# A change to a kernel

A Trainium2 kernel in raw Bass. Each change is traced through the code before it is run; then its result is given, and at the end why.

## The inputs

From the reference program:

~~~python
kernel_name = 'mk_seq_postln_d1_jaxref_r4_667b9b'
~~~

The reference program's inputs, by name, type and shape:

~~~text
L0_attn_hidden_states: float32 [4, 2048, 256]
L0_attn_Wq: float32 [256, 256]
L0_attn_Wk: float32 [256, 256]
L0_attn_Wv: float32 [256, 256]
L0_attn_Wb: float32 [4, 256]
L0_attn_conv_q: float32 [256, 4]
L0_attn_conv_k: float32 [256, 4]
L0_attn_conv_v: float32 [256, 4]
L0_attn_fir_s: float32 [4, 64, 3]
L0_attn_fir_m: float32 [4, 64, 15]
L0_attn_fir_l: float32 [4, 64, 63]
L0_attn_gate_w: float32 [4, 5, 256]
L0_attn_gate_b: float32 [4, 5]
L0_attn_log_temp: float32 [4, 1]
L0_attn_eps_param: float32 [4, 1]
L0_attn_norm_w: float32 [64]
L0_attn_Wo: float32 [256, 256]
L0_ffn_w1_w: float32 [1024, 256]
L0_ffn_w1_s: float32 [1024]
L0_ffn_w2_w: float32 [1024, 256]
L0_ffn_w2_s: float32 [1024]
L0_ffn_h1_w: float32 [1024, 1024]
L0_ffn_h1_s: float32 [1024]
L0_ffn_h2_w: float32 [1024, 1024]
L0_ffn_h2_s: float32 [1024]
L0_ffn_w3_w: float32 [256, 1024]
L0_ffn_w3_s: float32 [256]
~~~

## The kernel

This version passes the check below. Parts that the changes do not touch are left out, as marked.

~~~python
import concourse.bass as bass
from concourse import mybir
from contextlib import ExitStack
f32 = mybir.dt.float32
f32r = mybir.dt.float32r
i32 = mybir.dt.int32
ALU = mybir.AluOpType
ACT = mybir.ActivationFunctionType
AX = mybir.AxisListType
P = 128
BATCH, SEQ, D, HEADS = 4, 2048, 256, 4
DK = D // HEADS
KT = D // P
STEPS = SEQ // P
TOK = BATCH * P
CONV = 4
HALO = CONV - 1
XW = P + HALO
FIRS = (3, 15, 63)
NF = len(FIRS)
WIN = 64
FIRPAD = 3 * WIN
FCH = 4
TCH = 8
NTOE = 3
SHORT = (64 + 1 - FIRS[1]) // 16 * 16
CH = 32
NQ = P // CH
BH = BATCH * KT
NS = 2 * BH
GRP = STEPS * NS
SLOTS = GRP * NQ // P
PARTS = 4
# ... lines 34 to 42 stand in the diff
NGATE = HEADS * 5
NRAW = NGATE + HEADS + HEADS
LN_EPS = 1e-5
L2_EPS = 1e-6
C_ID, C_ATT, C_SEL, C_END = 0, P, P + P // 2, P + P // 2 + 2
HALVES = (slice(0, P // 2), slice(P // 2, P))
W1, W2, H1, H2, W3 = 0, KT * HID, 2 * KT * HID, 2 * KT * HID + HT * HID, 2 * KT * HID + 2 * HT * HID
W_END = W3 + HT * D
HC = 2 * CH
GB = BATCH // 2
GK = GB * KT
GS = 2 * GK
GROUPS = 2 * STEPS
RING = 4
WCH = W_END // GROUPS
class Stage:
    def __init__(self, nc, sems):
        self.nc, self.ctx, self.sems = nc, ExitStack(), sems
    def sb(self, name, shape, dt=f32):
        return self.ctx.enter_context(self.nc.sbuf_tensor(name, shape, dt))
    def ps(self, name, shape):
        return self.ctx.enter_context(self.nc.psum_tensor(name, shape, f32))
    def sem(self, name):
        return self.sems.enter_context(self.nc.semaphore(name))
    def pair(self, name):
        return [self.sem(f"{name}{i}") for i in range(2)]
def row(ap, t):
    names = [f"a{i}" for i in range(len(ap.shape) - 1)]
# ... lines 71 to 75 left out
def blocks_in(queue, io, keep, t):
    c = t // PART_STEPS
    if c >= 2 and t % PART_STEPS == 0:
        queue.wait_ge(keep["tri_in"][c % 2], c // 2 * 16 * NQ * PART_STEPS)
    for q in range(NQ):
        first = q // 2 * PGRP + t * NS % PGRP
        queue.dma_start(keep["tri"][first:first + NS, c * PSLOTS + q % 2, :, :],
                        io["kk_s"][q * CH:q * CH + CH, t * NS:t * NS + NS, q * CH:q * CH + CH].rearrange("i n j -> n i j")
                        ).then_inc(keep["tri_in"][c % 2], 16)
def blocks_there(engine, keep, c):
    engine.wait_ge(keep["tri_in"][c % 2], (c // 2 + 1) * 16 * NQ * PART_STEPS)
class Substitution:
    def __init__(self, engine, keep, part, outer):
        self.engine, self.slots = engine, slice(part * PSLOTS, part * PSLOTS + PSLOTS)
        self.tri, self.outer = keep["tri"][:, self.slots, :, :], outer
        self.gamT, self.neg_gamT = keep["gamT"][:, self.slots, :], keep["neg_gamT"][:, self.slots, :]
    def scaled_columns(self):
        for r in range(0, CH, 8):
            g = self.neg_gamT[:, :, 0:r + 8]
            g = bass.AP(tensor=g.tensor, offset=g.offset, ap=[g.ap[0], g.ap[1], [0, 8], g.ap[2]])
            last = self.engine.tensor_tensor(self.tri[:, :, r:r + 8, 0:r + 8], self.tri[:, :, r:r + 8, 0:r + 8], g, ALU.mult)
        return last
    def products(self, j):
        return self.outer[:, 0:PSLOTS * (CH - 1 - j) * j].rearrange("p (s i c) -> p s i c", s=PSLOTS, c=j)
    def outer_product(self, j):
        row = self.tri[:, :, j, 0:j]
        row = bass.AP(tensor=row.tensor, offset=row.offset, ap=[row.ap[0], row.ap[1], [0, CH - 1 - j], row.ap[2]])
        return self.engine.tensor_tensor(self.products(j), bcast(self.tri[:, :, j + 1:CH, j], j), row, ALU.mult)
    def update(self, j):
        below = self.tri[:, :, j + 1:CH, 0:j]
        return self.engine.tensor_tensor(below, below, self.products(j), ALU.add)
    def scaled_rows(self):
        return self.engine.tensor_tensor(self.tri, self.tri, bcast(self.gamT, CH), ALU.mult)
    def zero_above(self):
        for i in range(CH - 1):
            last = self.engine.memset(self.tri[:, :, i, i + 1:CH], 0.0)
        return last
    def ones_on_diagonal(self):
        return self.engine.memset(self.tri.rearrange("p s i j -> p s (i j)")[:, :, 0:CH * CH:CH + 1], 1.0)
def project(nc, sems, io, keep):
    st = Stage(nc, sems)
    with st.ctx:
        w_qkv = st.sb("w_qkv", [P, KT, 3 * D])
        w_gate = st.sb("w_gate", [P, KT, NGATE + HEADS])
        taps = st.sb("taps", [P, 3 * KT, CONV])
        zero = st.sb("zero", [WIN, HEADS, BATCH * DK])
        xt = [st.sb(f"xt{i}", [P, KT, BATCH, XW]) for i in range(2)]
        acc = [st.sb(f"acc{i}", [P, BATCH, P]) for i in range(3)]
        yT = [st.sb(f"yT{i}", [P, 3 * KT, TOK]) for i in range(2)]
        sq = st.sb("sq", [P, KT, TOK])
        ktok = [st.sb(f"ktok{i}", [P, BATCH, D]) for i in range(2)]
        vtok = [st.sb(f"vtok{i}", [P, HEADS, BATCH, DK]) for i in range(2)]
        sqk = st.sb("sqk", [P, BATCH, D])
        NE = PART_STEPS * BATCH
        ebeta, half0, ssk0 = (st.sb(n, [P, NE, HEADS]) for n in ("ebeta", "half0", "ssk0"))
        gam0 = st.sb("gam0", [P, 2 * PART_STEPS, 2, GK])
        lg0, mx0 = st.sb("lg0", [P, NE, HEADS, 5]), st.sb("mx0", [P, NE * HEADS])
        win0, toe, prm, itemp, eps, slope = (keep[n] for n in ("win0", "toe", "prm", "itemp", "eps", "slope"))
        NT = STEPS * BATCH
        proj = [st.ps(f"proj{i}", [P, BATCH, 2 * P]) for i in range(2)]
# ... lines 136 to 142 stand in the diff
        ident, headsel = const[:, C_ID:C_ID + P], const[:, C_SEL:C_SEL + 2]
        loaded, prm_in, itemp_done, to_exp0 = (st.sem(f"p1_{n}") for n in ("loaded", "prm_in", "itemp_done", "to_exp0"))
        zeroed = st.sem("p1_zeroed")
        zero_stored = st.sem("p1_zero_stored")
        xt_ready = st.pair("p1_xt_ready")
        proj_ready, tap_done = st.sem("p1_proj_ready"), st.sem("p1_tap_done")
        conv_step, conv_done, silu_done = st.sem("p1_conv_step"), st.sem("p1_conv_done"), st.sem("p1_silu_done")
        sq_done, sqk_done, kk_summed = st.sem("p1_sq_done"), st.sem("p1_sqk_done"), st.sem("p1_kk_summed")
        kk_stored = st.pair("p1_kk_stored")
        exp0_done, gam0_link, gam0_done, gam0_turned, gam0_out = (
            st.sem(f"p1_{n}") for n in ("exp0_done", "gam0_link", "gam0_done", "gam0_turned", "gam0_out"))
        kk_ready, ktok_ready, vtok_ready, small_ready = (st.sem(f"p1_{n}_ready") for n in ("kk", "ktok", "vtok", "small"))
        kk_out, ktok_out, vtok_out, small_out = (st.sem(f"p1_{n}_out") for n in ("kk", "ktok", "vtok", "small"))
        qk_stored, k_stored, v_stored = (st.pair(f"p1_{n}_stored") for n in ("qk", "k", "v"))
        NL = 4
        CB = 3 * KT
        with nc.Block() as block:
            @block.sync
            def _(sp):
                sp.dma_start(const[:, :], io["const"]).then_inc(loaded, 16)
                sp.dma_start(w_qkv[:, :, :], io["w_qkv"]).then_inc(loaded, 16)
                sp.dma_start(w_gate[:, :, :], io["w_gate"]).then_inc(loaded, 16)
                sp.dma_start(taps[:, :, :], io["taps"]).then_inc(loaded, 16)
                src = io["prm"]
                sp.dma_start(keep["prm"][:, :], bass.AP(tensor=src.tensor, offset=0, ap=[[0, P], [1, NGATE + 2 * HEADS]])
                             ).then_inc(prm_in, 16)
                def load(t, p):
                    sp.dma_start(xt[p][:, :, :, :], row(io["xt"], t)).then_inc(xt_ready[p], 16)
                def store(t, p, more):
# ... lines 172 to 179 left out
                    sp.wait_ge(ktok_out, n)
# ... lines 181 to 194 left out
                for first in range(0, GRP, WIN):
                    for q in range(1, NQ, 2):
                        sp.dma_start(io["f_s"][first:first + WIN, q, :, :].rearrange("n i j -> n (i j)"),
                                     zero[:, :, :].rearrange("p h d -> p (h d)")).then_inc(zero_stored, 16)
                for t in range(STEPS):
                    store(t, t % 2, t + 2 < STEPS)
                for p in range(2):
                    sp.wait_ge(qk_stored[p], 8 * STEPS)
                    sp.wait_ge(k_stored[p], 8 * STEPS + 16)
                    sp.wait_ge(v_stored[p], 64 * (STEPS // 2) + 16 * (1 - p))
                sp.wait_ge(zero_stored, 16 + 16 * (GRP // WIN) * (NQ // 2))
                sp.wait_ge(prm_in, 16)
                for p in range(2):
                    sp.wait_ge(kk_stored[p], 8 * STEPS + 16)
            @block.tensor
            def _(pe):
                pe.wait_ge(loaded, 16 * NL)
                def products(t, p, cb):
                    pe.wait_ge(conv_done, t * CB + cb + 1)
                    for half in range(2):
                        for k in range(KT):
                            last = nc.tensor.matmul(
                                proj[cb % 2][:, 2 * half:2 * half + 2, 0:XW], w_qkv[:, k, cb * P:cb * P + P],
                                xt[p][:, k, 2 * half:2 * half + 2, :], start=(k == 0), stop=(k == KT - 1))
                    last.then_inc(proj_ready, 1)
                def turn(src):
                    for b in range(BATCH):
                        for hh in range(KT):
                            last = nc.tensor.transpose(tok[:, b, hh * P:hh * P + P], src(hh, b), ident)
                    return last
                def keys(t, p):
# ... lines 226 to 238 stand in the diff
                    if first:
                        pe.wait_ge(kk_out, t * 4 + 2)
                    for j in range(4):
                        s = first * 2 + j
                        b, hh = s // KT, s % KT
                        for par in range(2):
                            kt = yT[p][64 * par:64 * par + DK, KT + hh, b * P:b * P + P]
                            last = nc.tensor.matmul(side[par][:, j * P:j * P + P], kt, kt, start=True, stop=True)
                            if j == 3:
                                last.then_inc(kk_ready, 1)
                def small(t, p):
                    pe.wait_ge(kk_out, t * 4 + 4)
                    for b in range(BATCH):
                        for k in range(KT):
                            for out in HALVES:
                                nc.tensor.matmul(gates[out, b, :], xt[p][:, k, b, HALO + out.start:HALO + out.stop], w_gate[:, k, :],
                                                 start=(k == 0), stop=(k == KT - 1))
                    pe.wait_ge(sq_done, t + 1)
                    for hh in range(KT):
                        for b in range(BATCH):
                            for out in HALVES:
# ... lines 260 to 265 stand in the diff
                    turn(lambda hh, b: yT[p][:, 2 * KT + hh, b * P:b * P + P]).then_inc(vtok_ready, 1)
                after = {0: keys, 1: lambda t, p: squared(t, p, 2), 2: small, 4: values}
                def step(t, p, n, follow):
                    pe.wait_ge(xt_ready[p], n * 16 + 16)
                    for cb in range(CB):
                        products(t, p, cb)
                        if follow and cb in after:
                            after[cb](t - 1, 1 - p)
                for t in range(STEPS):
                    step(t, t % 2, t // 2, t > 0)
                for piece in after.values():
                    piece(STEPS - 1, 1)
            @block.scalar
            def _(act):
                for n in range(NTOE):
                    toeplitz(act, io, keep, n)
                act.wait_ge(prm_in, 16)
                nc.scalar.activation(itemp[:, :], prm[:, NGATE:NGATE + HEADS], ACT.Exp, scale=-1.0).then_inc(itemp_done, 1)
                act.wait_ge(loaded, 16 * NL)
                def silu(t, p, cb):
                    act.wait_ge(conv_done, t * CB + cb + 3)
                    nc.scalar.activation(yT[p][:, cb, :].rearrange("p (b n) -> p b n", b=BATCH),
                                         acc[cb % 3][:, :, :], ACT.Silu).then_inc(silu_done, 1)
                def keys_out(t, p, n):
                    c = t // PART_STEPS - 1
                    if c in range(PARTS - 1) and t % PART_STEPS == 1:
                        act.wait_ge(gam0_turned, c + 1)
                        for scale, dst in ((-1.0, keep["neg_gamT"]), (1.0, keep["gamT"])):
                            nc.scalar.activation(dst[:, c * PSLOTS:c * PSLOTS + PSLOTS, :], gam_ps.rearrange("p (q i) -> p q i", i=CH),
                                                 ACT.Copy, scale=scale).then_inc(gam0_out, 1)
                    act.wait_ge(ktok_ready, t + 1)
                    act.wait_ge(k_stored[p], n * 16 + 16)
                    act.wait_ge(sqk_done, t + 1)
                    nc.scalar.activation(ktok[p][:, :, :], tok[:, :, :], ACT.Copy).then_inc(ktok_out, 1)
                    act.wait_ge(kk_stored[p], n * 16 + 16)
                    squared_out(t, p, 0)
                def squared_out(t, p, first):
                    for g in range(first, first + 2):
                        act.wait_ge(kk_ready, t * 4 + g + 1)
                        c = g * 4
                        nc.scalar.activation(kfull[p][:, c:c + 4, :], side[g % 2][:, :].rearrange("p (s n) -> p s n", n=P),
                                             ACT.Copy).then_inc(kk_out, 1)
                def step(t, p, n, follow, fresh):
                    for cb in range(CB):
                        act.wait_ge(proj_ready, t * CB + cb + 1)
                        if cb >= 3:
                            act.wait_ge(silu_done, t * CB + cb - 2)
                        nc.scalar.activation(acc[cb % 3][:, :, :], proj[cb % 2][:, :, HALO:XW], ACT.Copy,
                                             scale=taps[:, cb, HALO:CONV]).then_inc(tap_done, 1)
                        if follow and cb == 0:
                            keys_out(t - 1, 1 - p, n)
                        if follow and cb == 1:
                            squared_out(t - 1, 1 - p, 2)
                        if cb >= 1:
                            if cb == 1 and not fresh:
                                act.wait_ge(qk_stored[p], (n + 1 - p) * 16)
                                act.wait_ge(sq_done, t - 1)
                                act.wait_ge(vtok_ready, t - 1)
                            silu(t, p, cb - 1)
                    silu(t, p, CB - 1)
                    act.wait_ge(silu_done, t * CB + CB)
                for p in range(2):
                    act.sem_inc(k_stored[p], 16)
                    act.sem_inc(kk_stored[p], 16)
                step(0, 0, 0, False, True)
                for t in range(1, STEPS):
                    step(t, t % 2, (t - 1) // 2, True, t < 2)
                    if t % PART_STEPS == 0:
                        c = t // PART_STEPS - 1
                        act.wait_ge(small_out, t + 1)
                        if c:
                            act.wait_ge(gam0_done, c)
                        nc.scalar.activation(ebeta[:, :, :], raw[:, c * NE:c * NE + NE, NGATE:NGATE + HEADS], ACT.Exp,
                                             scale=-1.0).then_inc(exp0_done, 1)
                        act.wait_ge(to_exp0, c + 1)
                        nc.scalar.activation(lg0[:, :, :, :], lg0[:, :, :, :], ACT.Exp).then_inc(exp0_done, 1)
                keys_out(STEPS - 1, 1, STEPS // 2 - 1)
                squared_out(STEPS - 1, 1, 2)
            @block.vector
            def _(dve):
                dve.wait_ge(loaded, 16 * NL)
                dve.wait_ge(prm_in, 16)
                dve.sem_inc(conv_done, 2)
                dve.sem_inc(small_out, 1)
# ... lines 350 to 353 left out
                def convolution(t, cb):
                    dve.wait_ge(tap_done, t * CB + cb + 1)
                    for j in range(HALO):
                        if j:
                            dve.wait_ge(conv_step, (t * CB + cb) * (HALO - 1) + j)
                        nc.vector.scalar_tensor_tensor(
                            out=acc[cb % 3][:, :, :], in0=proj[cb % 2][:, :, j:j + P], scalar=taps[:, cb, j:j + 1],
                            in1=acc[cb % 3][:, :, :], op0=ALU.mult, op1=ALU.add,
# ... lines 362 to 366 left out
                def values_out(t, p, n):
                    dve.wait_ge(vtok_ready, t + 1)
                    dve.wait_ge(v_stored[p], n * 64 + 16)
                    nc.vector.tensor_copy(vtok[p][:, :, :, :].rearrange("p h b d -> p b h d"),
                                          tok[:, :, :].rearrange("p b (h d) -> p b h d", d=DK)).then_inc(vtok_out, 1)
# ... lines 372 to 381 left out
                def first_logits(c):
# ... lines 383 to 386 left out
                    dve.wait_ge(small_out, (c + 1) * PART_STEPS + 1)
# ... lines 388 to 391 left out
                def first_scales(c):
                    dve.wait_ge(kk_summed, (c + 1) * PART_STEPS + 2)
                    nc.vector.tensor_scalar(ssk0[:, :, :].rearrange("p (t b) h -> p t (b h)", b=BATCH),
                                            kk[:, c * PART_STEPS:(c + 1) * PART_STEPS, :], L2_EPS, None, ALU.add)
# ... lines 396 to 399 left out
                    if c:
                        dve.wait_ge(gam0_turned, c)
                    by_matrix(nc, gam0, half0[:, :, :]).then_inc(gam0_done, 1)
                def step(t, p, n, follow):
                    for cb in range(CB):
                        convolution(t, cb)
                        if follow and cb == 2:
                            small_copies(t - 1)
                        if follow and cb == 4:
                            values_out(t - 1, 1 - p, n)
                step(0, 0, 0, False)
                for t in range(1, STEPS):
                    step(t, t % 2, (t - 1) // 2, True)
                    if t % PART_STEPS == 0:
                        first_logits(t // PART_STEPS - 1)
                        first_scales(t // PART_STEPS - 1)
                    if t % PART_STEPS == 1 and t > 1:
                        first_shares(t // PART_STEPS - 1)
                small_copies(STEPS - 1)
                values_out(STEPS - 1, 1, STEPS // 2 - 1)
            @block.gpsimd
            def _(pool):
                nc.gpsimd.memset(zero[:, :, :], 0.0).then_inc(zeroed, 1)
                nc.gpsimd.memset(win0[0:WIN, 0:BATCH, :], 0.0)
                for i in range(NTOE):
                    nc.gpsimd.memset(toe[i][0:SHORT, 0:NF - 1, :, :], 0.0).then_inc(keep["toe_zero"], 1)
                pool.sem_inc(sqk_done, 2)
                def squares(t, p):
                    pool.wait_ge(small_ready, t)
                    pool.wait_ge(silu_done, t * CB + KT)
                    nc.gpsimd.tensor_tensor(sq[:, :, :], yT[p][:, 0:KT, :], yT[p][:, 0:KT, :],
                                            ALU.mult).then_inc(sq_done, 1)
                def key_squares(t, p):
                    pool.wait_ge(ktok_out, t + 1)
                    pool.wait_ge(kk_summed, t + 2)
                    nc.gpsimd.tensor_tensor(sqk[:, :, :], ktok[p][:, :, :], ktok[p][:, :, :], ALU.mult).then_inc(sqk_done, 1)
                pool.wait_ge(loaded, 16 * NL)
                for t in range(STEPS + 1):
                    if t < STEPS:
# ... lines 439 to 448 stand in the diff
                            pool.wait_ge(keep["sub_link"], c * SUB_LINKS + 2)
                            sub.ones_on_diagonal()
# ... lines 451 to 461 stand in the diff
        pool.wait_ge(keep["sub_link"], c * SUB_LINKS + 2 * j)
        sub.outer_product(j).then_inc(keep["sub_link"], 1)
        pool.wait_ge(keep["sub_link"], c * SUB_LINKS + 2 * j + 1)
        sub.update(j).then_inc(keep["sub_link"], 1)
def early_rows(pool, sub, keep, c):
    pool.wait_ge(keep["sub_link"], (c + 1) * SUB_LINKS)
    sub.scaled_rows().then_inc(keep["inv_done"][0], 1)
def gate_logits(nc, link, keep, lg, mx, rows):
    temp = bcast(bcast_mid(keep["itemp"][:, :], rows.stop - rows.start), 5)
    link(nc.vector.tensor_tensor(lg[:, :, :, :].rearrange("p t h f -> p t (h f)"), keep["raw"][:, rows, 0:NGATE],
                                 bcast_mid(keep["prm"][:, 0:NGATE], rows.stop - rows.start), ALU.add))
    link(nc.vector.tensor_tensor(lg[:, :, :, :], lg[:, :, :, :], temp, ALU.mult))
    lgf = lg[:, :, :, :].rearrange("p t h f -> p (t h) f")
    link(nc.vector.tensor_reduce(mx[:, :], lgf, AX.X, ALU.max))
    return nc.vector.tensor_tensor(lgf, lgf, bcast(mx[:, :], 5), ALU.subtract)
def gate_shares(nc, link, keep, lg, mx, rows):
    n = rows.stop - rows.start
    lgf = lg[:, :, :, :].rearrange("p t h f -> p (t h) f")
    link(nc.vector.tensor_reduce(mx[:, :], lgf, AX.X, ALU.add))
    link(nc.vector.reciprocal(mx[:, :], mx[:, :]))
    by_head = mx[:, :].rearrange("p (t h) -> p t h", h=HEADS)
    link(nc.vector.tensor_tensor(by_head, by_head, bcast_mid(keep["slope"][:, :], n), ALU.mult))
    link(nc.vector.tensor_tensor(lgf, lgf, bcast(mx[:, :], 5), ALU.mult))
    return nc.vector.tensor_tensor(keep["pw"][:, :, :, rows].rearrange("p h f t -> p t h f"), lg[:, :, :, :],
                                   bcast(bcast_mid(keep["eps"][:, :], n), 5), ALU.add)
def toeplitz(act, io, keep, n):
    toe, toe_in = keep["toe"][n % NTOE], keep["toe_in"][n % NTOE]
    act.dma_start(toe[:, NF - 1, :, :], io["toe_long"][n]).then_inc(toe_in, 16)
    act.dma_start(toe[SHORT:, 0:NF - 1, :, :], io["toe_short"][n]).then_inc(toe_in, 16)
def by_matrix(nc, gam, half):
    for par in range(2):
        last = nc.vector.tensor_copy(gam[:, :, par, :],
                                     half.rearrange("p (v b) (k r) -> p v r (b k)", v=2 * PART_STEPS, r=2)[:, :, par, :])
    return last
def turn_scales(nc, out, gam, ident):
    for rows in HALVES:
        last = nc.tensor.matmul(out[rows, :], gam[rows, :, :, :].rearrange("p t r s -> p (t r s)"), ident[rows, rows],
                                start=True, stop=True)
    return last
def weights_fir(nc, sems, io, keep):
    st = Stage(nc, sems)
    with st.ctx:
        half = st.sb("half", [P, PART_STEPS * BATCH, HEADS])
        lg = st.sb("lg", [P, PART_STEPS * BATCH, HEADS, 5])
        mx = st.sb("mx", [P, PART_STEPS * BATCH * HEADS])
        beta = st.sb("beta", [P, PART_STEPS * BATCH, HEADS])
        ssk = st.sb("ssk", [P, STEPS * BATCH, HEADS])
        rq = st.sb("rq", [P, STEPS * BATCH, HEADS])
        gam = st.sb("gam", [P, 2 * PART_STEPS, 2, GK])
# ... lines 511 to 522 left out
        ident = const[:, C_ID:C_ID + P]
# ... lines 524 to 528 left out
        gam_ps = gam_bank[:, 0:PGRP]
# ... lines 530 to 534 left out
        LAST = slice((PARTS - 1) * PART_STEPS * BATCH, STEPS * BATCH)
        def inverses_there(engine, c):
            if c < PARTS - 1:
                engine.wait_ge(keep["inv_done"][0], c + 1)
            else:
                engine.wait_ge(keep["inv_done"][1], 1)
        exps, roots = st.sem("p2_exps"), st.sem("p2_roots")
        chain, to_exp, to_root, pw_done = st.sem("p2_chain"), st.sem("p2_to_exp"), st.sem("p2_to_root"), st.sem("p2_pw_done")
        gam_done, gam_turned, upper_zero = st.sem("p2_gam_done"), st.sem("p2_gam_turned"), st.sem("p2_upper_zero")
        inv_stored, turned = st.sem("p2_inv_stored"), st.sem("p2_turned")
        turned_stored = st.pair("p2_turned_stored")
        tables_turned, tables_out = st.sem("p2_tables_turned"), st.sem("p2_tables_out")
        win_in = st.pair("p2_win_in")
        conv_ready, weighed, two_done = st.sem("p2_conv_ready"), st.sem("p2_weighed"), st.sem("p2_two_done")
        mixed_done, mixed_stored = st.sem("p2_mixed_done"), st.pair("p2_mixed_stored")
        columns_scaled, above_zero = st.sem("p2_columns_scaled"), st.sem("p2_above_zero")
        with nc.Block() as block:
            @block.sync
            def _(sp):
                def windows(h, i):
                    e, t = i // BATCH, i % BATCH * (STEPS // BATCH)
                    steps = slice(t, t + STEPS // BATCH)
                    after = slice(t + 1, t + 1 + STEPS // BATCH)
                    parts = [(slice(0, P), slice(0, P), after)] if e else [
                        (slice(0, WIN), slice(WIN, P), steps), (slice(WIN, P), slice(0, WIN), after)]
                    for rows, tokens, ts in parts:
                        sp.dma_start(win[h % 2][rows, e * NT + t * BATCH:e * NT + steps.stop * BATCH, :],
                                     io["v_s"][h, tokens, ts, :, :].rearrange("p t b d -> p (t b) d")).then_inc(win_in[h % 2], 16)
                def store(h):
                    sp.wait_ge(mixed_done, (h + 1) * NG)
# ... lines 565 to 572 stand in the diff
                    if h + 1 < HEADS and g < BATCH:
                        windows(h + 1, 2 * g)
                        windows(h + 1, 2 * g + 1)
                    if h and g == 2:
                        store(h - 1)
                    if n in D_OUT:
                        c = D_OUT[n]
                        inverses_there(sp, c)
                        blocks_out("g_s", 0, tri[:, c * PSLOTS, :, :], c, inv_stored)
                    if n in T_OUT:
                        c = T_OUT[n]
                        sp.wait_ge(turned, c + 1)
# ... lines 585 to 593 stand in the diff
                def convolve(n):
                    h, g, part = n // NG, n % NG, n // PER_TOE
                    if g == 0 and h:
                        pe.wait_ge(win_in[h % 2], (h + 1) // 2 * (16 * NWIN))
                    if n % PER_TOE == 0:
                        pe.wait_ge(toe_in[part % NTOE], part // NTOE * 32 + 32)
                    if n >= 2:
                        pe.wait_ge(weighed, n - 1)
                    for c in range(FCH):
                        last = nc.tensor.matmul(conv[n % 2][:, c // 2, c % 2 * NF * WIN:(c % 2 + 1) * NF * WIN],
                                                win[h % 2][:, :, g * FCH + c], toe[part % NTOE][:, :, n % PER_TOE * FCH + c, :],
                                                start=True, stop=True)
                    last.then_inc(conv_ready, 1)
                pe.wait_ge(keep["toe_zero"], NTOE)
                convolve(0)
                convolve(1)
                pe.wait_ge(gam_done, 1)
                turn_scales(nc, gam_ps, gam, ident).then_inc(gam_turned, 1)
                pe.wait_ge(pw_done, 1)
                for h in range(HEADS):
                    for f in range(NF):
                        for e in range(2):
                            part = slice(e * WIN, e * WIN + WIN)
                            c = (h * NF + f) * WIN
                            last = nc.tensor.matmul(pw_ps[part, c:c + WIN], pw[part, h, f, :], ident[part, part],
                                                    start=True, stop=True)
                last.then_inc(tables_turned, 1)
                for n in range(2, NGRP):
                    convolve(n)
            @block.scalar
            def _(act):
# ... lines 625 to 631 stand in the diff
                nc.scalar.activation(beta[:, :, :], raw[:, LAST, NGATE:NGATE + HEADS], ACT.Exp, scale=-1.0).then_inc(exps, 1)
                act.wait_ge(to_exp, 1)
                nc.scalar.activation(lg[:, :, :, :], lg[:, :, :, :], ACT.Exp).then_inc(exps, 1)
                act.wait_ge(tables_turned, 1)
                act.wait_ge(to_root, 1)
                nc.scalar.activation(pwT[:, :, :].rearrange("p h (f m) -> p (h f) m", m=WIN)[:, :, ::-1],
                                     pw_ps.rearrange("p (n m) -> p n m", m=WIN), ACT.Copy).then_inc(tables_out, 1)
                act.wait_ge(gam_turned, 1)
                for scale, dst in ((-1.0, keep["neg_gamT"]), (1.0, keep["gamT"])):
                    nc.scalar.activation(dst[:, SLOTS - PSLOTS:SLOTS, :], gam_ps.rearrange("p (q i) -> p q i", i=CH),
                                         ACT.Copy, scale=scale).then_inc(tables_out, 1)
                nc.scalar.activation(scales[:, 0, :, :].rearrange("p t (b h) -> p (t b) h", b=BATCH), ssk[:, :, :], ACT.Sqrt)
                nc.scalar.activation(rq[:, :, :], rq[:, :, :], ACT.Sqrt).then_inc(roots, 1)
                for n in range(HEADS * DK // TCH - NTOE):
                    act.wait_ge(conv_ready, (n + 1) * PER_TOE)
                    toeplitz(act, io, keep, n + NTOE)
                    if n in TURNS:
                        turn(TURNS[n])
            @block.vector
            def _(dve):
                links = [0]
                def link(ins):
                    links[0] += 1
                    ins.then_inc(chain, 1)
                    dve.wait_ge(chain, links[0])
                gate_logits(nc, link, keep, lg, mx, LAST).then_inc(to_exp, 1)
                link(nc.vector.tensor_scalar(ssk[:, :, :].rearrange("p (t b) h -> p t (b h)", b=BATCH), kk[:, :, :],
                                             L2_EPS, None, ALU.add))
# ... lines 660 to 685 left out
                sub = Substitution(nc.vector, keep, PARTS - 1, outer)
                for n in range(NGRP):
                    weigh(n)
                    if n == 1:
                        blocks_there(dve, keep, PARTS - 1)
                        dve.wait_ge(tables_out, 3)
                        dve.wait_ge(above_zero, 1)
                        sub.scaled_columns().then_inc(columns_scaled, 1)
# ... lines 694 to 696 left out
                    if 4 <= n < SUB_END:
                        for i in range(((n - 4) * 5 + 3) // 4, ((n - 4) * 5 + 8) // 4):
                            link(sub.update(i // 2 + 1) if i % 2 else sub.outer_product(i // 2 + 1))
                    if n == SUB_END:
                        dve.wait_ge(upper_zero, 1)
                        sub.scaled_rows().then_inc(keep["inv_done"][1], 1)
            @block.gpsimd
            def _(pool):
                late = Substitution(nc.gpsimd, keep, PARTS - 1, None)
                blocks_there(pool, keep, PARTS - 1)
                late.zero_above().then_inc(above_zero, 1)
                sub = Substitution(nc.gpsimd, keep, PARTS - 2, keep["outer0"])
                early_columns(pool, sub, keep, PARTS - 2, EARLY_END, CH - 1)
                early_rows(pool, sub, keep, PARTS - 2)
# ... lines 711 to 722 left out
def delta(nc, sems, io, keep):
    st = Stage(nc, sems)
    with st.ctx:
# ... lines 726 to 745 left out
        S = st.sb("S", [P, 2, GK, 2, DK])
# ... lines 747 to 770 left out
        ident = const[:, C_ID:C_ID + P]
# ... lines 772 to 794 left out
        with nc.Block() as block:
            @block.sync
            def _(sp):
                def group_in(v, r, n):
# ... lines 799 to 809 left out
                    for half, name in enumerate(("f_s", "g_s")):
                        sp.dma_start(tt[r][:, :, half * CH:half * CH + CH], io[name][mats].rearrange("s q i j -> (q i) s j")).then_inc(prep_in[p], 16)
                def slots_in(part, t):
                    rows, u = slice(part * HC, part * HC + HC), 2 * t + part
                    for first, end in ((0, GB), (GB, BATCH)) if u % RING == RING - 1 else ((0, BATCH),):
                        r = (u + first // GB) % RING
                        places = slice(r, r + (end - first) // GB)
                        sp.dma_start(vtok[rows, :, places, :, :].rearrange("p h r b d -> p h (r b d)"),
                                     io["v_s"][:, rows, t + 1, first:end, :].rearrange("h p b d -> p h (b d)")).then_inc(slots[part][t % 2], 16)
                        sp.dma_start(mix[rows, places, :, :, :].rearrange("p r b h d -> p (r b h) d"),
                                     io["mix_s"][part, t, first:end, :, :, :].rearrange("b h m d -> m (b h) d")).then_inc(slots[part][t % 2], 16)
# ... lines 821 to 865 left out
            def _(pe):
# ... lines 867 to 890 left out
                def first_round(v, r):
                    pe.wait_ge(a_out, v)
                    for c in range(GS):
                        for rows in HALVES:
# ... lines 895 to 897 left out
                def second_round(v, r):
                    pe.wait_ge(n_out, v + 1)
                    for c in range(GS):
                        for rows in HALVES:
# ... lines 902 to 940 left out
                def turn(u, r):
                    pe.wait_ge(on_done, u + 1)
                    pe.wait_ge(res_done, u + 2)
                    for k in range(GK):
                        last = nc.tensor.transpose(turned[:, k, :], o[r % 2][:, k, :, :].rearrange("p r d -> p (r d)"), ident)
# ... lines 946 to 984 left out
            def _(act):
# ... lines 986 to 1033 left out
                for n in range(3):
                    for rows, first in ((slice(0, HC), 0), (slice(HC, P), 1)):
                        if n < 2:
                            last = nc.scalar.activation(tables[rows, n, first:first + GROUPS, :], sources[n][rows, :, :], ACT.Copy)
                        else:
                            for b in range(GB):
                                last = nc.scalar.activation(
                                    tables[rows, n, first:first + GROUPS, b * HEADS:b * HEADS + HEADS],
# ... lines 1042 to 1211 left out
def ffn(nc, sems, io, keep):
    outer = Stage(nc, sems)
    with outer.ctx:
# ... lines 1215 to 1227 left out
        ident = keep["const"][:, C_ID:C_ID + P]
# ... lines 1229 to 1256 left out
        with nc.Block() as block:
            @block.sync
            def _(sp):
                sp.dma_start(scol[:, :], io["scol"]).then_inc(par_in, 16)
                src = io["srow"]
                sp.dma_start(srow[:, :], bass.AP(tensor=src.tensor, offset=0, ap=[[0, P], [1, D]])).then_inc(par_in, 16)
# ... lines 1263 to 1267 left out
                def stream(t):
                    w = io["ffn_w"]
                    for n in range(WBLOCKS):
                        sp.wait_ge(blk_used, t * WBLOCKS + n + 1)
                        if n < HT:
                            for j, base in enumerate((W1, W2)):
# ... lines 1274 to 1300 left out
            def _(pe):
                def turn(p, n):
                    pe.wait_ge(x_in[p], n * 16 + 16)
                    for k in range(KT):
                        for b in range(BATCH):
                            last = nc.tensor.transpose(T[:, k, b * P:b * P + P], x1[p][:, b, k * P:k * P + P], ident)
                    last.then_inc(tr_ready, 1)
                def layers(t, general):
# ... lines 1309 to 1318 left out
                    for layer in range(3):
                        kts = HT if layer else KT
                        for m in range(HT):
# ... lines 1322 to 1324 left out
                            for j in range(1 if layer else 2):
# ... lines 1326 to 1333 left out
                                for k in range(kts):
# ... lines 1335 to 1339 left out
                                    for i, part in enumerate(parts):
# ... lines 1341 to 1345 left out
                def last_layer(t, general):
# ... lines 1347 to 1358 left out
                    else:
                        for first in range(2):
                            for k in range(HT):
                                if first == 0:
                                    pe.wait_ge(lo_done, t * BLOCKS + 2 * HT + k + 1)
                                for i in range(2):
                                    for b in (first, first + 2):
# ... lines 1366 to 1522 left out
def build(nc, io):
    sems = ExitStack()
    with sems:
        whole = Stage(nc, sems)
        with whole.ctx:
# ... lines 1528 to 1532 left out
            early = Stage(nc, sems)
            with early.ctx:
                keep["raw"] = early.sb("raw", [P, STEPS * BATCH, NRAW])
                keep["prm"] = early.sb("prm", [P, NGATE + 2 * HEADS])
                keep["kk"] = early.sb("kk", [P, STEPS, BATCH * HEADS])
                keep["tri"] = early.sb("tri", [P, SLOTS, CH, CH])
                keep["tri_in"], keep["inv_done"] = early.pair("tri_in"), early.pair("inv_done")
                keep["gamT"], keep["neg_gamT"] = early.sb("gamT", [P, SLOTS, CH]), early.sb("neg_gamT", [P, SLOTS, CH])
                keep["outer0"] = early.sb("outer0", [P, PSLOTS * (CH // 2) * (CH // 2)])
                keep["sub_link"] = early.sem("sub_link")
                keep["itemp"], keep["eps"], keep["slope"] = (early.sb(n, [P, HEADS]) for n in ("itemp", "eps", "slope"))
                keep["win0"] = early.sb("win0", [P, 2 * STEPS * BATCH, DK])
                keep["toe"] = [early.sb(f"toe{i}", [P, NF, TCH, WIN]) for i in range(NTOE)]
                keep["toe_in"], keep["toe_zero"] = [early.sem(f"toe_in{i}") for i in range(NTOE)], early.sem("toe_zero")
# ... lines 1547 to 1554 left out
def host_layout(np, a):
# ... lines 1556 to 1568 left out
    for f, (n, k) in enumerate(zip(("fir_s", "fir_m", "fir_l"), FIRS)):
# ... lines 1570 to 1583 left out
SCRATCH = {
# ... lines 1585 to 1588 left out
    "f_s": (GRP, NQ, CH, CH),
    "g_s": (GRP, NQ, CH, CH),
# ... lines 1591 to 1594 left out
def kernel(**inputs):
# ... lines 1596 to 1600 left out
    io = {k[3:]: nc.dram_tensor(k, v.shape, f32, kind="ExternalInput").ap() for k, v in arrays.items()}
    for k, shape in SCRATCH.items():
        io[k] = nc.dram_tensor(k, shape, f32).ap()
    io["out"] = nc.dram_tensor("out", (BATCH, SEQ, D), f32, kind="ExternalOutput").ap()
# ... lines 1605 to 1607 left out
~~~

## The check

Each version is built for the chip and then run in the instruction-level simulator with its race detector on. The run must end, and the outputs must be finite and agree with the reference within bounds. A version can fail by a data race, a semaphore race, a deadlock, NaN or inf, wrong values, a read of memory that it has not written, or a refusal by the build. The simulator fills memory that was never written with NaN and refuses most reads of bytes that still belong to an earlier tile.

## Change 1, to the kernel above

~~~diff
--- before.py
+++ after.py
@@ -34,9 +34,9 @@
 PART_STEPS = STEPS // PARTS
 PSLOTS = SLOTS // PARTS
 PGRP = GRP // PARTS
-EARLY_COLS = {6: (0, 1, 8), 7: (0, 8, 14), 8: (0, 14, 20), 9: (0, 20, 31),
-              10: (1, 1, 8), 11: (1, 8, 14), 12: (1, 14, 20), 13: (1, 20, 31),
-              14: (2, 1, 8), 15: (2, 8, 15), 16: (2, 15, 25)}
+EARLY_COLS = {6: ((0, 1, 8),), 7: ((0, 8, 14),), 8: ((0, 14, 20),), 9: ((0, 20, 28),),
+              10: ((0, 28, 31), (1, 1, 6)), 11: ((1, 6, 12),), 12: ((1, 12, 18),), 13: ((1, 18, 24),),
+              14: ((1, 24, 31), (2, 1, 4)), 15: ((2, 4, 10),), 16: ((2, 10, 25),)}
 EARLY_END = 25
 HID = 1024
 HT = HID // P
@@ -136,7 +136,7 @@
         side = [st.ps(f"side{i}", [P, 512]) for i in range(2)]
         tok = st.ps("tok", [P, BATCH, D])
         gates = side[0][:, 0:BATCH * 24].rearrange("p (b n) -> p b n", b=BATCH)
-        gam_ps = side[0][:, P:P + PGRP]
+        gam_ps = side[1][:, P:P + PGRP]
         norms = side[1][:, 0:BATCH * HEADS].rearrange("p (b n) -> p b n", b=BATCH)
         kfull = [st.sb(f"kfull{i}", [P, NS, P]) for i in range(2)]
         const, raw, kk = keep["const"], keep["raw"], keep["kk"]
@@ -226,13 +226,9 @@
                     pe.wait_ge(silu_done, t * CB + 2 * KT)
                     pe.wait_ge(vtok_out, t + 1)
                     pe.wait_ge(small_out, t + 1)
-                    c = t // PART_STEPS - 1
-                    early = c in range(PARTS - 1) and t % PART_STEPS == 1
-                    if early:
-                        pe.wait_ge(gam0_done, c + 1)
-                        turn_scales(nc, gam_ps, gam0, ident).then_inc(gam0_turned, 1)
                     turn(lambda hh, b: yT[p][:, KT + hh, b * P:b * P + P]).then_inc(ktok_ready, 1)
-                    if early:
+                    c = (t - 1) // PART_STEPS - 1
+                    if c in range(PARTS - 1):
                         pe.wait_ge(gam0_out, 2 * c + 2)
                     squared(t, p, 0)
                 def squared(t, p, first):
@@ -260,6 +256,10 @@
                                 last = nc.tensor.matmul(norms[out, b, 2 * hh:2 * hh + 2], sq[:, hh, b * P + out.start:b * P + out.stop],
                                                         headsel, start=True, stop=True)
                     last.then_inc(small_ready, 1)
+                    c = t // PART_STEPS - 1
+                    if c in range(PARTS - 1) and t % PART_STEPS == 0:
+                        pe.wait_ge(gam0_done, c + 1)
+                        turn_scales(nc, gam_ps, gam0, ident).then_inc(gam0_turned, 1)
                 def values(t, p):
                     pe.wait_ge(silu_done, t * CB + CB)
                     pe.wait_ge(ktok_out, t + 1)
@@ -439,10 +439,11 @@
                         squares(t, t % 2)
                     if t:
                         key_squares(t - 1, 1 - t % 2)
-                    if t in EARLY_COLS:
-                        c, first, end = EARLY_COLS[t]
+                    for c, first, end in EARLY_COLS.get(t, ()):
                         sub = Substitution(nc.gpsimd, keep, c, keep["outer0"])
                         if first == 1:
+                            blocks_there(pool, keep, c)
+                            sub.zero_above().then_inc(keep["sub_link"], 1)
                             pool.wait_ge(gam0_out, 2 * c + 2)
                             pool.wait_ge(keep["sub_link"], c * SUB_LINKS + 1)
                             sub.scaled_columns().then_inc(keep["sub_link"], 1)
@@ -451,11 +452,6 @@
                         early_columns(pool, sub, keep, c, first, end)
                         if end == CH - 1:
                             early_rows(pool, sub, keep, c)
-                    if t % PART_STEPS == 1 and t > 1:
-                        c = t // PART_STEPS - 1
-                        if c < PARTS - 1:
-                            blocks_there(pool, keep, c)
-                            Substitution(nc.gpsimd, keep, c, None).zero_above().then_inc(keep["sub_link"], 1)
 SUB_LINKS = 2 + 2 * (CH - 2)
 def early_columns(pool, sub, keep, c, first, end):
     for j in range(first, end):
@@ -565,8 +561,9 @@
                     sp.dma_start(io["mix_s"][:, :, :, h, :, :].rearrange("e t b m d -> (e t b) m d"),
                                  mixed[h % 2][:, :, :]).then_inc(mixed_stored[h % 2], 16)
                 def blocks_out(name, odd, src, c, stored):
-                    sp.dma_start(io[name][c * PGRP:c * PGRP + PGRP, odd:NQ:2, :, :].rearrange("n q i j -> q n (i j)"),
-                                 src.rearrange("p i j -> p (i j)")).then_inc(stored, 16)
+                    for chunk, rows in enumerate(HALVES):
+                        sp.dma_start(io[name][c * PGRP:c * PGRP + PGRP, 2 * chunk + odd, :, :].rearrange("n i j -> n (i j)"),
+                                     src[rows, :, :].rearrange("p i j -> p (i j)")).then_inc(stored, 16)
                 for n in range(HEADS * DK // TCH):
                     h, g = n // (DK // TCH), n % (DK // TCH)
                     sp.wait_ge(conv_ready, (n + 1) * PER_TOE)
@@ -585,9 +582,9 @@
                         blocks_out("g_s", 1, turned_inv[c % 2][:, 1, :, :], c, turned_stored[c % 2])
                         blocks_out("f_s", 0, turned_inv[c % 2][:, 0, :, :], c, turned_stored[c % 2])
                 store(HEADS - 1)
-                sp.wait_ge(inv_stored, 16 * PARTS)
+                sp.wait_ge(inv_stored, 32 * PARTS)
                 for u in range(2):
-                    sp.wait_ge(turned_stored[u], 32 * (PARTS // 2))
+                    sp.wait_ge(turned_stored[u], 64 * (PARTS // 2))
                     sp.wait_ge(mixed_stored[u], 16 * (HEADS // 2))
             @block.tensor
             def _(pe):
@@ -625,7 +622,7 @@
                 def turn(c):
                     inverses_there(act, c)
                     if c >= 2:
-                        act.wait_ge(turned_stored[c % 2], 32 * (c // 2))
+                        act.wait_ge(turned_stored[c % 2], 64 * (c // 2))
                     nc.scalar.activation(turned_inv[c % 2][:, :, :, :],
                                          tri[:, c * PSLOTS:c * PSLOTS + PSLOTS, :, :].rearrange("p q i c -> p q c i"),
                                          ACT.Copy).then_inc(turned, 1)
~~~

### Trace

1. Hunks.
- `EARLY_COLS`: now lists of pieces; part 0 ends at t=10, part 1 at t=14, part 2 at column 25 in t=16.
- `gam_ps` moves from `side[0]` to `side[1]`, columns 128..191. GRP=256, PGRP=64, PART_STEPS=4, SLOTS=8, PSLOTS=2.
- PE `keys`: `turn_scales` and its `gam0_done` wait are removed; the `gam0_out` wait now uses `c = (t - 1) // 4 - 1` on every step.
- PE `small`: `turn_scales` is added after `small_ready`, for `t % 4 == 0`, t = 4, 8, 12.
- Pool: `blocks_there` and `zero_above` move into the `first == 1` branch; the old block goes.
- SP `blocks_out`: two DMAs per call instead of one.
- `inv_stored` total becomes 128, `turned_stored` total 128; Act `turn` waits for `64 * (c // 2)`.

2. Banks. `proj` is 2 tiles of [P,4,256] fp32 = 4 KiB each, 4 banks; `side` takes 2 banks; `tok` 2 banks; the total is unchanged. `side[1]` is one bank and holds `norms` (columns 0..15), `gam_ps` (128..191) and the `par=1` outputs of `squared`. The bank `side[0]` holds `gates`.

3. When `gam0_done` arrives; is the new PE wait satisfiable? PE `small(4)` runs in PE step 5 after cb=2, and waits for `gam0_done >= 1` after its `small_ready` increment. The increment is `by_matrix(nc, gam0, half0).then_inc(gam0_done, 1)`, which follows left-out lines 396 to 399. Two readings exist: the line ends `first_scales`, called after DVE step 4, or it ends `first_shares`, called after DVE step 5. `first_shares` is called in the printed loop but its `def` is not printed; the order of printed definitions is `first_logits` (382), `first_scales` (392), then `step` (403).

4. Locating `first_shares`. It could be defined in lines 372 to 381, which must also hold `small_copies` unless that sits in 362 to 366, in 388 to 391, or in 396 to 399. Line 395 ends `tensor_scalar(... ALU.add)` with no `.then_inc` chained; lines 396 to 399 then compute `half0` from `ssk0` and `ebeta`. `gate_shares` writes `pw`, which has nothing to do with `gam0`, so `first_shares` most naturally wraps only `gate_shares`. `first_scales` waits `kk_summed >= (c+1)*4 + 2` = 6, the key sums of step 3, available around step 4. The indentation and the name favour `by_matrix` ending `first_scales`. The deciding lines are left out.

5. Under that reading, DVE step 4 needs PE products of step 4 and `values(3)`, all ahead of PE step 5; `first_scales(0)` needs `exp0_done`, from Act after its step 4 with `small_out >= 5` (small_copies(3) plus the initial increment). Neither depends on PE step 5, so `gam0_done >= 1` is met. For c=1, `dve.wait_ge(gam0_turned, 1)` refers to `small(4)`, long done by DVE step 8. No cycle forms here.

6. Act side. `keys_out(5)` runs in Act step 6 at cb=0: `act.wait_ge(gam0_turned, 1)`, met by `small(4)` in PE step 5; then two Copies read `gam_ps` and bring `gam0_out` to 2. PE `keys(5)`, c = 4//4 - 1 = 0, waits `gam0_out >= 2` before `squared(5, p, 0)` overwrites `side[1]`. keys(6..8) repeat the same wait; keys(9) waits 4; keys(13..15) wait 6; keys(1..4) have c=-1; keys(0) has c=-2. The gam data survives until read: between `small(4)` and `keys(5)` PE writes only `tok` and `proj`. The `start=True` of `turn_scales` clears bits, not data, so `norms` stay readable.

7. Neighbours of the moved `turn_scales` in `side[1]`. Who reads `norms` of step 4? The `small_ready` increment on the last `norms` matmul releases DVE `small_copies(4)`, called in DVE step 5 at cb=2; the consumer of `gates` and `norms` signals `small_out`, which PE `keys` waits on (`pe.wait_ge(small_out, t + 1)`) before reusing the `side` banks. Its body is left out, but `raw` has NRAW = NGATE + 2*HEADS columns, 24 from `gates` and 4 from `norms`, so it reads `norms` out of `side[1]`.

8. Is that read ordered with the PE write of `gam_ps`? After `last.then_inc(small_ready, 1)` (value 5) PE waits only `gam0_done >= 1`, which was raised after DVE step 4, before `small_copies(4)` is issued. So PE starts `turn_scales` at once, writing `side[1]` columns 128..191 on partitions 0..63 and 64..127, all four quadrants. DVE, released by the same `small_ready`, reads `side[1]` columns 0..15 on all partitions. No `small_out >= 6` wait stands before `turn_scales`; in the old place `pe.wait_ge(small_out, t + 1)` preceded it. The Trainium skill, "PSUM — Partial Sum Buffer", states that a TensorE write and a VectorE read on one bank and quadrant collide even at disjoint columns, and that guards must go by bank. The bytes are disjoint, the bank is shared, and nothing orders the two.

9. The Act read of `gam_ps` in `keys_out(5)` against DVE's read of `norms`: Act step 6 follows `proj_ready` of step 6, whose products wait `conv_done` counts from later DVE convolutions of step 5, issued after `small_copies(4)`. That pair is indirectly ordered.

10. The other reading of step 3. If `by_matrix` ends `first_shares`, `gam0_done` comes after DVE step 5, whose `convolution(5, 3)` needs `proj_ready` for cb=3, which PE issues after `small(4)` ends. That is a cycle and a deadlock; the old placement in `keys(5)`, PE step 6, would fit that timing as well. The bank overlap would not arise then, since PE would stall before the write.

11. Pool. `sub_link` counts: `zero_above` gives c*62+1, `scaled_columns` +2, then 2 per column up to 62. At t=10, part 0 ends with `early_rows` waiting 62, then part 1 `zero_above` raises 63, matching `c * SUB_LINKS + 1`. `outer0` reuse follows update 30, waited at 62. `gam0_out >= 4` at t=10 comes from `keys_out(9)` in Act step 10. Column ranges are contiguous: 1..31, 1..31, 1..25 = `EARLY_END`.

12. `blocks_out`. Partitions 0..63 go to q = odd, 64..127 to q = 2 + odd, the same mapping as `q n` over `odd:NQ:2`. `inv_stored`: 4 calls × 32 = 128. `turned_stored[u]`: 2 parts × 2 calls × 32 = 128; `turn(2)` waits 64, the full count of part 0. Counts agree.

13. Weighing. The printed lines show an unguarded PE write into the bank of `side[1]` while DVE drains `norms`, first at t=4, under the likelier reading of where `gam0_done` is raised. A deadlock follows only under the less likely reading, and a pass only if the detector tracks bytes rather than banks. The forecast is a PSUM bank conflict.

Verdict before the run: it fails with a data race (chance of passing: 27 in 100).

### Result

The version failed with a data race.

~~~text
PsumBankConflict: PSUM bank conflict (core 0): DVE READ(side1) and the earlier PE WRITE(side1) both use PSUM bank 5, partitions 0-31, and nothing orders them: the earlier instruction is PE instruction #445 and engine DVE is only synchronized with PE instructions through #444.
Prior Instruction I-889 :  PE Matmult wait:S[p1_gam0_done]>=1 out=[dt.float32@side1_set+128:[[512, 64], [1, 64]]] in=[dt.float32@const_set:[[194, 64], [1, 64]], dt.float32@gam0_set:[[64, 64], [1, 64]]] start_tensor_calc=True stop_tensor_calc=True tile_size=(64, 64) tile_position=(0, 0) 
Current Instruction I-3037 : DVE TensorCopy out=[dt.float32@raw_set+472:[[1792, 128], [28, 4], [1, 4]]] in=[dt.float32@side1_set:[[512, 128], [1, 16]]]  update:S[p1_small_out]++1
~~~

## Trying a fix

Step 8 found this: PE #445 is `turn_scales` of `small(4)`, and `raw_set+472` is row 16, column 24, the norms copy of `small_copies(4)`. Its `small_out` increment reaches 6, so PE must wait for `t + 2` before writing `side1`.

~~~diff
--- before.py
+++ after.py
@@ -259,4 +259,5 @@
                     c = t // PART_STEPS - 1
                     if c in range(PARTS - 1) and t % PART_STEPS == 0:
+                        pe.wait_ge(small_out, t + 2)
                         pe.wait_ge(gam0_done, c + 1)
                         turn_scales(nc, gam_ps, gam0, ident).then_inc(gam0_turned, 1)
~~~

The wait puts the DVE read of `norms` before every `turn_scales` write, at t = 4, 8 and 12. No cycle is visible: `small_copies(4)` needs only the cb=2 convolution of step 5, whose products PE has already issued. The run also shows `gam0_done` reached 1 in time. What remains is a second fault, in the moved Pool pieces or the doubled store counts, perhaps against a left-out wait. Chance of passing: 88 in 100.

The patched version passed the check.

The run confirms that waiting for `small_out >= t + 2` removes the conflict without a deadlock; the patched version was not run on a chip. The patch cures the fault. PE gives up starting `turn_scales` while DVE drains `gates` and `norms`. "needs only the cb=2 convolution" is false: the message has DVE synchronized with PE through #444, likely through `small_ready`, which `small(4)` raises before the new wait. The value 6 rests on the left-out body of `small_copies`.

## Why change 1 failed

The rule is that of the Trainium skill, "PSUM — Partial Sum Buffer": accesses by two engines to one bank and quadrant must be ordered, disjoint columns included. In the original kernel `turn_scales` stood in `keys(5)`, behind `pe.wait_ge(small_out, t + 1)`, which kept it after DVE's read of step 4.

By that page, a chip raises `PSUM_COLLISION` and the reader mostly gets wrong data when the two accesses overlap in time (not run).

The trace in hindsight. Step 8 decided it. Steps 3 to 5 rested on left-out lines for where `gam0_done` is raised, and step 7 inferred the body of `small_copies`. The failing run settles what mattered in both: PE passed its `gam0_done` wait before DVE read `norms` of step 4, and that DVE copy reads `side1` and increments `small_out`. The deadlock of step 10 does not arise; the patched version keeps the same `gam0_done` wait in `small` and ends. The doubt of step 13 is settled too: the detector tracks banks and partitions, not only bytes.

To carry over. When a matmul is moved or its PSUM output re-aliased, list every view that shares the bank and check that the wait on those views' readers still precedes the write. A write placed right after the increment that releases another engine's read of that bank, with no wait for that read in between, is unordered with it; where the two share a quadrant, disjoint columns do not make it safe.
